# Reworked layer-bias fold at the end of the attention phase, final normalisation moved from VectorE to GpSimd, and a reordered expert-phase prologue

A Trainium2 kernel in raw Bass, reviewed for correctness before it was run.

## The reference

~~~python
import numpy as np
import jax
import jax.numpy as jnp
def _softmax(x, axis=-1):
    return jax.nn.softmax(x, axis=axis)
def _gelu(x):
    return jax.nn.gelu(x, approximate=True)
def _silu(x):
    return jax.nn.silu(x)
def _sigmoid(x):
    return jax.nn.sigmoid(x)
def _layernorm(x, axis=-1, eps=1e-05):
    m = jnp.mean(x, axis=axis, keepdims=True)
    v = jnp.var(x, axis=axis, keepdims=True)
    return (x - m) / jnp.sqrt(v + eps)
def _scatter_add(tgt, idx, src, axis=0):
    return tgt.at[idx].add(src)
def _segment_sum(src, seg, n):
    return jax.ops.segment_sum(src, seg, n)
kernel_name = 'mk_sandwich_d1_jaxref_r8_c86aa6'
def setup_inputs(seed: int=0):
    np.random.seed(seed)
    _w = jnp.asarray
    def _L0_attn_setup():
        import jax, jax.numpy as jnp
        import numpy as np
        NUM_HEADS = 16
        EPS = 1e-05
        key = jax.random.key(seed)
        k1, k2, k3 = jax.random.split(key, 3)
        b, n, d = (2, 256, 128)
        x = jax.random.normal(k1, (b, n, d), dtype=jnp.float32)
        wqkv = jax.random.normal(k2, (d, 3 * d), dtype=jnp.float32) * (1.0 / np.sqrt(d))
        wo = jax.random.normal(k3, (d, d), dtype=jnp.float32) * (1.0 / np.sqrt(d))
        return {'x': x, 'wqkv': wqkv, 'wo': wo}
    _L0_attn_in = _L0_attn_setup()
    def _L0_ffn_setup():
        import jax, jax.numpy as jnp
        import numpy as np
        L, E, H, F, K = (4, 4, 128, 512, 2)
        B, S = (4, 256)
        EPS = 1e-05
        def _moe_layer(x, rw, rb, g, b, w1, b1, w2, b2):
            logits = jnp.einsum('bsh,he->bse', x, rw) + rb
            probs = jax.nn.softmax(logits, axis=-1)
            vals, idx = jax.lax.top_k(probs, K)
            vals = vals / vals.sum(axis=-1, keepdims=True)
            mu = x.mean(axis=-1, keepdims=True)
            xc = x - mu
            xhat = xc * jax.lax.rsqrt((xc * xc).mean(axis=-1, keepdims=True) + EPS)
            xe = xhat[None] * g[:, None, None, :] + b[:, None, None, :]
            h = jax.nn.gelu(jnp.einsum('ebsh,ehf->ebsf', xe, w1) + b1[:, None, None, :], approximate=False)
            y = jnp.einsum('ebsf,efh->ebsh', h, w2) + b2[:, None, None, :]
            expert_out = x[None] + y
            comb = jnp.einsum('bsk,bske->bse', vals, jax.nn.one_hot(idx, E, dtype=x.dtype))
            return jnp.einsum('bse,ebsh->bsh', comb, expert_out)
        key = jax.random.key(seed)
        ks = jax.random.split(key, 4)
        return {'hidden_states': jax.random.normal(ks[0], (B, S, H), jnp.float32), 'router_w': 0.02 * jax.random.normal(ks[1], (L, H, E), jnp.float32), 'router_b': jnp.zeros((L, E), jnp.float32), 'ln_g': jnp.ones((L, E, H), jnp.float32), 'ln_b': jnp.zeros((L, E, H), jnp.float32), 'w1': 0.02 * jax.random.normal(ks[2], (L, E, H, F), jnp.float32), 'b1': jnp.zeros((L, E, F), jnp.float32), 'w2': 0.02 * jax.random.normal(ks[3], (L, E, F, H), jnp.float32), 'b2': jnp.zeros((L, E, H), jnp.float32)}
    _L0_ffn_in = _L0_ffn_setup()
    _d = {'L0_attn_x': _L0_attn_in['x'], 'L0_attn_wqkv': _L0_attn_in['wqkv'], 'L0_attn_wo': _L0_attn_in['wo'], 'L0_ffn_router_w': _L0_ffn_in['router_w'], 'L0_ffn_router_b': _L0_ffn_in['router_b'], 'L0_ffn_ln_g': _L0_ffn_in['ln_g'], 'L0_ffn_ln_b': _L0_ffn_in['ln_b'], 'L0_ffn_w1': _L0_ffn_in['w1'], 'L0_ffn_b1': _L0_ffn_in['b1'], 'L0_ffn_w2': _L0_ffn_in['w2'], 'L0_ffn_b2': _L0_ffn_in['b2']}
    _x0 = _d['L0_attn_x']
    _d['L0_attn_x'] = jax.random.normal(jax.random.fold_in(jax.random.key(seed), 1), (32, 256, 128), dtype=_x0.dtype)
    del _x0
    return _d
def reference(L0_attn_x, L0_attn_wqkv, L0_attn_wo, L0_ffn_router_w, L0_ffn_router_b, L0_ffn_ln_g, L0_ffn_ln_b, L0_ffn_w1, L0_ffn_b1, L0_ffn_w2, L0_ffn_b2):
    def _L0_attn_ref(x, wqkv, wo):
        import jax, jax.numpy as jnp
        import numpy as np
        NUM_HEADS = 16
        EPS = 1e-05
        b, n, d = x.shape
        h = NUM_HEADS
        hd = d // h
        qkv = x @ wqkv
        q, k, v = jnp.split(qkv, 3, axis=-1)
        q = jax.nn.relu(q)
        k = jax.nn.relu(k)
        split_heads = lambda t: t.reshape(b, n, h, hd).transpose(0, 2, 1, 3)
        q, k, v = (split_heads(q), split_heads(k), split_heads(v))
        kv = jnp.cumsum(k[..., :, None] * v[..., None, :], axis=2)
        num = jnp.einsum('bhnd,bhnde->bhne', q, kv)
        k_sum = jnp.cumsum(k, axis=2)
        den = jnp.einsum('bhnd,bhnd->bhn', q, k_sum)[..., None] + EPS
        y = num / den
        y = y.transpose(0, 2, 1, 3).reshape(b, n, d)
        return y @ wo
    def _L0_ffn_ref(hidden_states, router_w, router_b, ln_g, ln_b, w1, b1, w2, b2):
        import jax, jax.numpy as jnp
        import numpy as np
        L, E, H, F, K = (4, 4, 128, 512, 2)
        B, S = (4, 256)
        EPS = 1e-05
        def _moe_layer(x, rw, rb, g, b, w1, b1, w2, b2):
            logits = jnp.einsum('bsh,he->bse', x, rw) + rb
            probs = jax.nn.softmax(logits, axis=-1)
            vals, idx = jax.lax.top_k(probs, K)
            vals = vals / vals.sum(axis=-1, keepdims=True)
            mu = x.mean(axis=-1, keepdims=True)
            xc = x - mu
            xhat = xc * jax.lax.rsqrt((xc * xc).mean(axis=-1, keepdims=True) + EPS)
            xe = xhat[None] * g[:, None, None, :] + b[:, None, None, :]
            h = jax.nn.gelu(jnp.einsum('ebsh,ehf->ebsf', xe, w1) + b1[:, None, None, :], approximate=False)
            y = jnp.einsum('ebsf,efh->ebsh', h, w2) + b2[:, None, None, :]
            expert_out = x[None] + y
            comb = jnp.einsum('bsk,bske->bse', vals, jax.nn.one_hot(idx, E, dtype=x.dtype))
            return jnp.einsum('bse,ebsh->bsh', comb, expert_out)
        x = hidden_states
        for l in range(L):
            x = _moe_layer(x, router_w[l], router_b[l], ln_g[l], ln_b[l], w1[l], b1[l], w2[l], b2[l])
        return x
    x = L0_attn_x
    x = x + _layernorm(_L0_attn_ref(_layernorm(x, axis=-1), L0_attn_wqkv, L0_attn_wo), axis=-1)
    x = x + _layernorm(_L0_ffn_ref(_layernorm(x, axis=-1), L0_ffn_router_w, L0_ffn_router_b, L0_ffn_ln_g, L0_ffn_ln_b, L0_ffn_w1, L0_ffn_b1, L0_ffn_w2, L0_ffn_b2), axis=-1)
    return x
_drawn_inputs = setup_inputs
def setup_inputs(seed=0):
    import zlib
    import numpy as np
    out = dict(_drawn_inputs(seed))
    spreads = {'L0_ffn_router_b': (0.0, 0.1),
     'L0_ffn_ln_g': (1.0, 0.6),
     'L0_ffn_ln_b': (0.0, 0.8),
     'L0_ffn_b1': (0.0, 0.535),
     'L0_ffn_b2': (0.0, 0.1)}
    factors = {}
    for name, (base, spread) in spreads.items():
        noise = np.random.default_rng([zlib.crc32(name.encode()), seed]).standard_normal(out[name].shape)
        drawn = base * np.exp(spread * noise) if base else spread * noise
        out[name] = jnp.asarray(drawn.astype(out[name].dtype))
    for name, factor in factors.items():
        out[name] = (out[name] * factor).astype(out[name].dtype)
    return out
~~~

## The kernel before

This version passed the check below.

Parts that the change does not touch are left out, as marked.

~~~python
import concourse.bass as bass
from concourse import mybir
from contextlib import ExitStack
F32 = mybir.dt.float32
F32R = mybir.dt.float32r
ALU = mybir.AluOpType
ACT = mybir.ActivationFunctionType
AX = mybir.AxisListType
ds = bass.ds
P = 128
BATCH, SEQ, D = 32, 256, 128
TOKENS = BATCH * SEQ
TILE = 512
NT = TOKENS // TILE
NB = TILE // P
HEADS, HD = 16, 8
G = 4
J = HEADS // G
R = 2
JR = HEADS // R
C = 64
PRIOR = SEQ // C - 1
L, E, F, FC = 4, 4, 512, 4
K = E * FC
EPS = 1e-5
TINY, NEVER = 1.2e-38, 3.0e38
BANKS = 4
PAIRS = 4
LEAD = 2 * PAIRS
def sandwich_kernel(nc, x, wqkv, wo, router_w, router_b, ln_g, ln_b, w1, b1, w2, b2, out):
    ctx = ExitStack()
    with ctx:
        def sb(name, shape, dt=F32, to=ctx):
            return to.enter_context(nc.sbuf_tensor(name, shape, dt))
        def sem(name):
            return ctx.enter_context(nc.semaphore(name))
# ... lines 37 to 47 left out
        rb = sb("rb", [P, L * E])
        onesf = sb("onesf", [P, P])
        order = sb("order", [P, E * E])
        half = sb("half", [P, NB])
        epsc = sb("epsc", [P, NB])
        LNG, LNB, B2 = 64, 80, 96
        s_wqkv, s_small, s_w1, s_w2 = sem("wqkv_in"), sem("small_in"), sem("w1_in"), sem("w2_in")
        s_pool0, s_pool1, s_pool2 = sem("pool_memset"), sem("pool_select"), sem("pool_bd")
        s_const = sem("constants_done")
        s_cols_ps, s_cols, s_b1_ps, s_b1f = sem("cols_psum"), sem("cols_ready"), sem("b1_psum"), sem("b1f_ready")
        s_whi, s_w1all = sem("router_high"), sem("w1_all_in")
        s_rwp = sem("router_split")
        s_alone = sem("wait_alone")
        s_x = sem("x_in")
        a_bn, a_mv, a_rs, a_ve, a_xn = sem("a_bn"), sem("a_mv"), sem("a_rstd"), sem("a_ve"), sem("a_xn")
        a_xT_ps, a_xT = sem("a_xT_psum"), sem("a_xT")
        a_q_ps, a_q, a_qx = sem("a_q_psum"), sem("a_q"), sem("a_q_spread")
        a_k_ps, a_k = sem("a_k_psum"), sem("a_k")
        a_kvtok_ps, a_kv = sem("a_kv_tokens_psum"), sem("a_kv_tokens")
# ... lines 67 to 80 left out
        with att:
            def asb(name, shape, dt=F32):
                return sb(name, shape, dt, att)
            def aps(name):
                return att.enter_context(nc.psum_tensor(name, [P, 512], F32))
# ... lines 86 to 99 left out
            VX = J * (D + HD)
# ... lines 101 to 104 left out
            sc = [asb(f"sc{i}", [P, HEADS * C]) for i in range(2)]
            w1all = asb("w1all", [P, (L - 1) * E * F])
            den, yT = asb("den", [P, TILE]), asb("yT", [P, TILE])
            rec = asb("rec", [P, TILE])
            o_sb, on = asb("o_sb", [P, TILE]), asb("on", [P, TILE])
            ps_s = [[aps(f"ps_s{n}{r}") for r in range(R)] for n in range(2)]
            ps_num = [aps(f"ps_num{c}") for c in range(2)]
            ps_a, ps_b = aps("ps_a"), aps("ps_b")
            by_seq = (ps_b, ps_a)
            def own_heads(buf, b):
                v = buf[:, b, :].rearrange("p (j n) -> p j n", j=J)[:, :, 0:D]
                return v.rearrange("p j (g x) -> p j g x", g=G)[:, :, :, 0:HD]
            block = att.enter_context(nc.Block())
            @block.sync
            def _(sp):
                sp.dma_start(blocks(x1[:, 0:TILE]), x_t[0]).then_inc(s_x, 16)
                sp.dma_start(wqkv_sb[:], wqkv).then_inc(s_wqkv, 16)
                sp.dma_start(wo_sb[:], wo).then_inc(s_wqkv, 16)
                with sp.Fori(1, NT) as t:
                    sp.wait_ge(s_x, t * 16)
                    sp.dma_start(blocks(x1[:, ds(t * TILE, TILE)]), x_t[ds(t, 1)].rearrange("o p b d -> p (o b) d")).then_inc(s_x, 16)
                sp.dma_start(rows[0:64, :], b1.rearrange("l e (c p) -> (l e c) p", p=P)).then_inc(s_small, 16)
                sp.dma_start(rows[LNG:LNG + 16, :], ln_g.rearrange("l e h -> (l e) h")).then_inc(s_small, 16)
                sp.dma_start(rows[LNB:LNB + 16, :], ln_b.rearrange("l e h -> (l e) h")).then_inc(s_small, 16)
                sp.dma_start(rows[B2:B2 + 16, :], b2.rearrange("l e h -> (l e) h")).then_inc(s_small, 16)
                sp.dma_start(rw[:].rearrange("h (l e) -> h l e", l=L), router_w.rearrange("l h e -> h l e")).then_inc(s_small, 16)
                sp.dma_start(rb[:], router_b.rearrange("l e -> (l e)").partition_broadcast(P)).then_inc(s_small, 16)
                for l in range(1, L):
                    sp.dma_start(w1all[:, (l - 1) * E * F:l * E * F].rearrange("h (e f) -> h e f", e=E),
                                 w1[l].rearrange("e h f -> h e f")).then_inc(s_w1all, 16)
                sp.dma_start(w1s[:].rearrange("h (e f) -> h e f", e=E), w1[0].rearrange("e h f -> h e f")).then_inc(s_w1, 16)
                for e in range(E):
                    sp.dma_start(blocks(w2s[:, e * F:(e + 1) * F]),
                                 w2[0, e].rearrange("(c p) h -> p c h", p=P)).then_inc(s_w2, 16)
            @block.gpsimd
            def _(pool):
                g = nc.gpsimd
                g.memset(ident[:], 0.0)
# ... lines 143 to 173 left out
            def _(dve):
# ... lines 175 to 290 left out
                    body(q * 2, 0, True, True, q * 6 - 1)
                    body(q * 2 + 1, 1, True, True, q * 6 + 2)
                body(NT - 2, 0, True, True, 3 * NT - 7)
                body(NT - 1, 1, True, False, 3 * NT - 4)
                divide(NT - 1)
                o_stats(NT - 1, 3 * NT - 2)
                make_x1(NT - 1, 3 * NT - 2)
                x1_stats(NT - 1, 3 * NT - 1)
                make_u(NT - 1, 3 * NT - 1)
                dve.wait_ge(s_b1_ps, 1)
                v.tensor_copy(cs[:], ps_s[0][0][:, 64:80])
                v.tensor_tensor(b1f[:], ps_s[0][0][:, 0:64], cols[:, 0:64], ALU.add).then_inc(s_b1f, 1)
            @block.scalar
            def _(act):
                a = nc.scalar
                def copy_o(t):
                    act.wait_ge(a_o_ps, t + 1)
                    if not isinstance(t, int) or t > 0:
                        act.wait_ge(a_on, t)
                    a.activation(o_sb[:], ps_b[:], ACT.Identity).then_inc(a_o, 1)
                def spread_q(par, heads):
                    for j in heads:
                        last = a.activation(qx[par][:, j, :], qT[par][:], ACT.Identity, scale=jmask[:, j:j + 1])
                    return last
                def evacuate(t, par):
                    act.wait_ge(a_xT_ps, t + 1)
                    a.activation(xnT[:], ps_a[:], ACT.Identity).then_inc(a_xT, 1)
                    act.wait_ge(a_q_ps, t + 1)
                    a.activation(qT[par][:], ps_b[:], ACT.Relu).then_inc(a_q, 1)
                    act.wait_ge(a_k_ps, t + 1)
                    a.activation(kT[par][:], ps_a[:], ACT.Relu).then_inc(a_k, 1)
                    act.wait_ge(a_q, t + 1)
                    spread_q(par, range(3))
# ... lines 324 to 333 left out
                    if not isinstance(t, int) or t > 0:
                        act.wait_ge(a_rec, t)
                    a.activation(den[:], ps_a[:], ACT.Identity, bias=epsc[:, 0:1]).then_inc(a_den, 1)
                act.wait_ge(s_pool2, 1)
                evacuate(0, 0)
                evacuate(1, 1)
                with act.Fori(1, NT // 2) as q:
                    copy_o(q * 2 - 2)
                    evacuate(q * 2, 0)
                    copy_o(q * 2 - 1)
                    evacuate(q * 2 + 1, 1)
                copy_o(NT - 2)
                copy_o(NT - 1)
                act.wait_ge(s_cols_ps, 1)
                a.activation(cols[:], ps_a[:, 0:112], ACT.Identity).then_inc(s_cols, 1)
            @block.tensor
            def _(pe):
                mm = nc.tensor.matmul
                def blk(b):
                    return slice(b * P, (b + 1) * P)
                def transposes(t):
                    pe.wait_ge(a_xn, t + 1)
                    if not isinstance(t, int) or t > 0:
                        pe.wait_ge(a_den, t)
                    for b in range(NB):
                        last = nc.tensor.transpose(ps_a[:, blk(b)], xn[:, blk(b)], ident[:])
                    last.then_inc(a_xT_ps, 1)
                def qk(t):
                    if not isinstance(t, int) or t > 1:
                        pe.wait_ge(a_o, t - 1)
                    pe.wait_ge(a_xT, t + 1)
                    mm(ps_b[:], wqkv_sb[:, 0:D], xnT[:], start=True, stop=True).then_inc(a_q_ps, 1)
                    mm(ps_a[:], wqkv_sb[:, D:2 * D], xnT[:], start=True, stop=True).then_inc(a_k_ps, 1)
                def kv_tokens(t):
                    for s in range(2):
                        pe.wait_ge(a_k if s else a_q, t + 1)
                        for b in range(2):
                            last = mm(by_seq[s][:, b * 2 * D:(b + 1) * 2 * D], xnT[:, blk(2 * s + b)], wqkv_sb[:, D:3 * D],
                                      start=True, stop=True)
                        last.then_inc(a_kvtok_ps, 1)
                def states(t, par):
                    for s in range(2):
                        pe.wait_ge(a_kv, t * 2 + s + 1)
                        def product(k, b, rows, **kw):
                            moving = own_heads(vx[par], 2 * s + b).rearrange("p j g e -> p g j e")[0:rows]
                            out = by_seq[s][:, k * D:(k + 1) * D].rearrange("p (g j e) -> p g j e", g=G, j=J)
# ... lines 380 to 450 left out
                    if nxt:
                        denominator(t + 1)
                body(0, 0, False, True)
                body(1, 1, True, True)
                with pe.Fori(1, NT // 2 - 1) as q:
                    body(q * 2, 0, True, True)
                    body(q * 2 + 1, 1, True, True)
                body(NT - 2, 0, True, True)
                body(NT - 1, 1, True, False)
                project(NT - 1)
                pe.wait_ge(s_small, 6 * 16)
                pe.wait_ge(a_den, NT)
                nc.tensor.transpose(ps_a[:, 0:112], rows[:], ident[0:112, 0:112]).then_inc(s_cols_ps, 1)
                pe.wait_ge(s_cols, 1)
                pe.wait_ge(s_w1all, (L - 1) * 16)
                pe.wait_ge(s_w1, 16)
                for n in range(L * E):
                    weights, at = (w1s, n * F) if n < E else (w1all, (n - E) * F)
                    for c in range(FC):
                        mm(ps_s[0][0][:, n * FC + c:n * FC + c + 1], weights[:, at + c * P:at + (c + 1) * P],
                           cols[:, LNB + n:LNB + n + 1], start=True, stop=True)
                mm(ps_s[0][0][:, 64:80], onesf[:], rw[:], start=True, stop=True).then_inc(s_b1_ps, 1)
        s1 = sem("hidden_psum")
        gel = sem("gelu_done")
        hi = sem("hidden_high")
        lo = sem("hidden_rest")
        s2 = sem("second_done")
        yev = sem("y_read")
        yadd = sem("y_partly_summed")
        zfin = sem("y_summed")
        yT_ps, upd = sem("y_token_major_psum"), sem("u_updated")
# ... lines 482 to 486 left out
        LINKS = 11
# ... lines 488 to 492 left out
        comb_rows = nc.dram_tensor("comb_rows", [2, E * TILE], F32).ap()
        exp = ExitStack()
        with exp:
            def esb(name, shape, dt=F32):
                return sb(name, shape, dt, exp)
            def eps(name):
                return exp.enter_context(nc.psum_tensor(name, [P, 512], F32))
# ... lines 500 to 502 left out
            hh = [esb(f"hh{n}", [P, 2 * TILE], F32R) for n in range(PAIRS)]
            hl = [esb(f"hl{n}", [P, 2 * TILE], F32R) for n in range(PAIRS)]
            xTh = [esb(f"xTh{n}", [P, TILE], F32R) for n in range(2)]
            xTl = [esb(f"xTl{n}", [P, TILE], F32R) for n in range(2)]
            xh = esb("xh", [P, TILE])
            bn, mv = esb("pbn", [P, NB, 6]), esb("pmv", [P, NB, 2])
            ve, rs, sd = esb("pve", [P, NB]), esb("prs", [P, NB]), esb("psd", [P, NB])
            fbn, fmv = esb("fbn", [P, NB, 6]), esb("fmv", [P, NB, 2])
            fve, frs = esb("fve", [P, NB]), esb("frs", [P, NB])
            fn, fo = esb("fn", [P, TILE]), [esb(f"fo{n}", [P, TILE]) for n in range(2)]
            lg, t1, t2, t3, lgf = (esb(n, [P, NB, E]) for n in ("lg", "t1", "t2", "t3", "lgf"))
            dd, cc = esb("dd", [P, NB, E, E]), esb("cc", [P, NB, E, E])
            rank, first, top2, second_first, signed, shift = (
                esb(n, [P, NB, E]) for n in ("rank", "first", "top2", "second_first", "signed", "shift"))
            ndiff, th = esb("ndiff", [P, NB]), esb("th", [P, NB])
            comb = esb("comb", [P, E, NB])
            csum = [esb(f"csum{n}", [P, NB]) for n in range(2)]
            combT = esb("combT", [E * NB, P])
            cb = [esb(f"cb{n}", [P, E, TILE]) for n in range(2)]
# ... lines 522 to 527 left out
            LG, CT = slice(0, NB * 2 * E), slice(128, 256)
# ... lines 529 to 546 left out
            def _(sp):
                def spread(n, par):
# ... lines 549 to 551 left out
                    sp.wait_ge(zfin, n)
                    sp.dma_start(cb[par][:].rearrange("p e n -> p (e n)"), comb_rows[par].partition_broadcast(P)).then_inc(p_bc, 16)
                def step(l, t, par, start=False, end=False, fin=False, nxt=True):
                    i = l * NT + t
                    if nxt:
                        spread(i + 1, 1 - par)
                    if start and not isinstance(l, int):
                        sp.wait_ge(c1, l * E + E)
                        sp.wait_ge(c2, l * E + E)
                        for e in range(E):
                            sp.dma_start(w1s[:, e * F:(e + 1) * F], w1[ds(l + 1, 1), e].rearrange("o h f -> (o h) f")).then_inc(s_w1, 16)
                            sp.dma_start(blocks(w2s[:, e * F:(e + 1) * F]),
                                         w2[ds(l + 1, 1), e].rearrange("o (c p) h -> p (o c) h", p=P)).then_inc(s_w2, 16)
                    if fin:
                        sp.wait_ge(f_o, t)
                        sp.dma_start(out_t[ds(t - 1, 1)].rearrange("o p b d -> p (o b) d"), blocks(fo[1 - par][:])).then_inc(f_out[1 - par], 16)
                sp.sem_inc(f_out[0], 16)
                sp.sem_inc(f_out[1], 16)
                sp.wait_ge(s_zero, 1)
                spread(0, 0)
                steps(sp, step)
                sp.wait_ge(f_o, NT)
                sp.dma_start(out_t[NT - 1], blocks(fo[1][:])).then_inc(f_out[1], 16)
                sp.wait_ge(f_out[0], NT // 2 * 16 + 16)
                sp.wait_ge(f_out[1], NT // 2 * 16 + 16)
            @block.gpsimd
            def _(pool):
                g = nc.gpsimd
                def prepare(n):
                    pool.wait_ge(p_mv, n + 1)
                    g.tensor_tensor(ve[:], mv[:, :, 1], epsc[:], ALU.add).then_inc(p_ve, 1)
                    pool.wait_ge(p_ve, n + 1)
                    g.tensor_tensor(rs[:], ve[:], half[:], ALU.pow).then_inc(p_rs, 1)
                    pool.wait_ge(p_rs, n + 1)
                    g.tensor_tensor(sd[:], ve[:], rs[:], ALU.mult).then_inc(p_sd, 1)
                def finish(t):
                    pool.wait_ge(f_mv, t + 1)
                    g.tensor_tensor(fve[:], fmv[:, :, 1], epsc[:], ALU.add).then_inc(f_ve, 1)
                    pool.wait_ge(f_ve, t + 1)
                    g.tensor_tensor(frs[:], fve[:], half[:], ALU.pow).then_inc(f_rs, 1)
                def step(l, t, par, start=False, end=False, fin=False, nxt=True):
                    i = l * NT + t
                    if nxt:
                        prepare(i + 1)
                    if fin:
                        finish(t - 1)
                prepare(0)
                steps(pool, step)
                finish(NT - 1)
            @block.scalar
            def _(act):
                a = nc.scalar
                def gelu(i, k):
                    act.wait_ge(s1, i * K + k + 1)
                    if k % 2 == 0:
                        act.wait_ge(lo, i * (K // 2) + k // 2 + 1)
                    a.activation(hg[k // 2 % PAIRS][:, k % 2 * TILE:(k % 2 + 1) * TILE], ps_h[k % BANKS][:], ACT.Gelu,
                                 bias=b1c[:, k:k + 1]).then_inc(gel, 1)
                def high(i, j):
                    act.wait_ge(gel, i * K + 2 * j + 2 + BANKS)
                    act.wait_ge(s2, i * (K // 2) + j + 1)
                    a.activation(hh[j % PAIRS][:], hg[j % PAIRS][:], ACT.Identity).then_inc(hi, 1)
                def prep_x(n, par):
                    act.wait_ge(p_xT_ps, n + 1)
                    a.activation(xTh[par][:], ps_t[:], ACT.Identity).then_inc(p_xhi, 1)
                def prep_tanh(n):
                    act.wait_ge(p_nd, n + 1)
                    a.activation(th[:], ndiff[:], ACT.Tanh, scale=-0.5).then_inc(p_th, 1)
                def prep_combT(n):
                    act.wait_ge(p_cT_ps, n + 1)
                    if not isinstance(n, int) or n > 0:
                        act.wait_ge(p_cw, n * 16)
                    a.activation(combT[:], ps_r[0:E * NB, CT], ACT.Identity).then_inc(p_cT, 1)
                def split_w1(l, e):
                    a.activation(w1h[:, e * F:(e + 1) * F], w1s[:, e * F:(e + 1) * F], ACT.Identity,
                                 scale=cols[:, ds(l * E + e + LNG, 1)]).then_inc(c1h, 1)
                def split_w2(e):
                    a.activation(w2h[:, e * F:(e + 1) * F], w2s[:, e * F:(e + 1) * F], ACT.Identity).then_inc(c2h, 1)
                def layer_bias(l):
                    a.activation(b1c[:], b1f[:, ds(l * K, K)], ACT.Identity).then_inc(s_bias, 1)
                    act.wait_ge(s_bias, l + 1)
                def step(l, t, par, start=False, end=False, fin=False, nxt=True):
                    i = l * NT + t
                    for j in range(K // 2):
# ... lines 636 to 639 left out
                        elif nxt:
                            if end:
                                act.wait_ge(gel, i * K + K + BANKS).then_inc(s_alone, 1)
                                layer_bias(l + 1)
                            gelu(i + 1, 0)
# ... lines 645 to 651 left out
                        if end and j % 2 == 1:
                            e = j // 2
                            if e == 0:
                                act.wait_ge(s_w1, (l + 1) * (E * 16) + 16)
                            act.wait_ge(s1, i * K + (e + 1) * FC).then_inc(s_alone, 1)
                            split_w1(l + 1, e)
                        if end and j in (5, 7):
# ... lines 659 to 661 left out
                            act.wait_ge(s2, i * (K // 2) + 2 * e + 2 + PAIRS)
                            split_w2(e)
                        if start and j in (1, 3):
                            e = j // 2 + 2
                            act.wait_ge(s2, i * (K // 2) + j // 2 * 2 - 2 + PAIRS)
                            split_w2(e)
                act.sem_inc(gel, BANKS)
                act.wait_ge(s_w1, 16)
                act.wait_ge(s_w2, E * 16)
                for e in range(E):
                    split_w1(0, e)
                prep_x(0, 0)
                split_w2(0)
                split_w2(1)
                prep_tanh(0)
                layer_bias(0)
                gelu(0, 0)
                gelu(0, 1)
                steps(act, step)
            @block.vector
            def _(dve):
                v = nc.vector
                def rest(i, j):
                    dve.wait_ge(hi, i * (K // 2) + j + 1)
                    n = j % PAIRS
                    v.tensor_tensor(hl[n][:], hg[n][:], hh[n][:].bitcast(F32), ALU.subtract).then_inc(lo, 1)
                def combine(n, e, par, bcol, pairs, reads, adds):
                    dve.wait_ge(s2, pairs)
                    if e:
                        dve.wait_ge(zfin if e == 1 else yadd, adds)
                    if e == 0:
                        dve.wait_ge(p_bc, n * 16 + 16)
                    v.scalar_tensor_tensor(acc[par][:] if e == 0 else z[:], ps_y[e % 2][:], cols[:, ds(bcol + e, 1)],
                                           cb[par][:, e, :], ALU.add, ALU.mult).then_inc(yev, 1)
                    if e:
                        dve.wait_ge(yev, reads)
                        v.tensor_tensor(acc[par][:], acc[par][:], z[:], ALU.add).then_inc(zfin if e == E - 1 else yadd, 1)
                def update(i, tp, par):
                    dve.wait_ge(yT_ps, i + 1)
                    for b in range(NB):
                        ub = u[:, ds(tp * TILE + b * P, P)]
                        last = v.scalar_tensor_tensor(ub, ub, csum[par][:, b:b + 1], ps_t[:, b * P:(b + 1) * P], ALU.mult, ALU.add)
                    last.then_inc(upd, 1)
                def prep_stats(t, n):
                    for b in range(NB):
                        last = v.bn_stats(bn[:, b, :], u[:, ds(t * TILE + b * P, P)])
                    last.then_inc(p_bn, 1)
                def prep_aggr(n):
                    dve.wait_ge(p_bn, n + 1).then_inc(s_alone, 1)
                    for b in range(NB):
                        last = v.bn_aggr(mv[:, b, :], bn[:, b, :])
# ... lines 713 to 719 left out
                def prep_rest(n, par):
                    dve.wait_ge(p_xhi, n + 1)
                    v.tensor_tensor(xTl[par][:], ps_t[:], xTh[par][:].bitcast(F32), ALU.subtract).then_inc(p_xlo, 1)
                def over_blocks(ap):
                    return ap.unsqueeze(1).to_broadcast([P, NB, E])
# ... lines 725 to 728 left out
                def router_logits(l, n):
# ... lines 730 to 733 left out
                    link(n, 1)
                    v.tensor_tensor(t1[:], lg[:], over_experts(sd[:]), ALU.mult).then_inc(p_link, 1)
                    link(n, 2)
                    v.tensor_tensor(t3[:], t1[:], t2[:], ALU.add).then_inc(p_link, 1)
                    link(n, 3)
                    v.tensor_tensor(lgf[:], t3[:], over_blocks(rb[:, ds(l * E, E)]), ALU.add).then_inc(p_link, 1)
                def router_rank(n):
                    link(n, 4)
                    v.tensor_tensor(dd[:], lgf[:].unsqueeze(2).to_broadcast([P, NB, E, E]),
                                    lgf[:].unsqueeze(3).to_broadcast([P, NB, E, E]), ALU.subtract).then_inc(p_link, 1)
                    link(n, 5)
                    v.tensor_tensor(cc[:].rearrange("p b e f -> p b (e f)"), dd[:].rearrange("p b e f -> p b (e f)"),
                                    order[:].unsqueeze(1).to_broadcast([P, NB, E * E]), ALU.is_ge).then_inc(p_link, 1)
                    link(n, 6)
                    v.reduce_sum(rank[:], cc[:], axis=AX.X).then_inc(p_link, 1)
                    link(n, 7)
                    v.tensor_scalar(first[:], rank[:], 0.0, None, ALU.is_equal)
                    v.tensor_scalar(top2[:], rank[:], 2.0, 0.5, ALU.is_lt, ALU.mult).then_inc(p_link, 1)
                def router_difference(n):
                    link(n, 8)
                    v.scalar_tensor_tensor(second_first[:], rank[:], 1.0, first[:], ALU.is_equal, ALU.subtract).then_inc(p_link, 1)
                    link(n, 9)
                    v.tensor_tensor(signed[:], second_first[:], lgf[:], ALU.mult).then_inc(p_link, 1)
                    link(n, 10)
                    v.reduce_sum(ndiff[:], signed[:], axis=AX.X).then_inc(p_nd, 1)
                def router_shares(n, par):
                    dve.wait_ge(p_th, n + 1)
                    v.scalar_tensor_tensor(shift[:], second_first[:], -0.5, over_experts(th[:]), ALU.mult, ALU.mult).then_inc(p_link, 1)
                    link(n, 11)
                    v.tensor_tensor(comb[:].rearrange("p e b -> p b e"), shift[:], top2[:], ALU.add).then_inc(p_comb, 1)
                    dve.wait_ge(p_comb, n + 1)
                    v.reduce_sum(csum[par][:], comb[:].rearrange("p e b -> p b e"), axis=AX.X).then_inc(p_sum, 1)
                def rest_w1(l, e, n):
                    dve.wait_ge(c1h, n)
                    v.scalar_tensor_tensor(w1l[:, e * F:(e + 1) * F], w1s[:, e * F:(e + 1) * F], cols[:, ds(l * E + e + LNG, 1)],
                                           w1h[:, e * F:(e + 1) * F].bitcast(F32), ALU.mult, ALU.subtract).then_inc(c1, 1)
                def rest_w2(e, n):
                    dve.wait_ge(c2h, n)
                    v.tensor_tensor(w2l[:, e * F:(e + 1) * F], w2s[:, e * F:(e + 1) * F],
                                    w2h[:, e * F:(e + 1) * F].bitcast(F32), ALU.subtract).then_inc(c2, 1)
                def finish_stats(t, i):
                    dve.wait_ge(upd, i + 1).then_inc(s_alone, 1)
                    for b in range(NB):
                        last = v.bn_stats(fbn[:, b, :], u[:, ds(t * TILE + b * P, P)])
                    last.then_inc(f_bn, 1)
                    dve.wait_ge(f_bn, t + 1).then_inc(s_alone, 1)
                    for b in range(NB):
                        last = v.bn_aggr(fmv[:, b, :], fbn[:, b, :])
                    last.then_inc(f_mv, 1)
                def finish_sum(t, par):
                    dve.wait_ge(f_rs, t + 1)
                    for b in range(NB):
                        last = v.tensor_scalar(fn[:, b * P:(b + 1) * P], u[:, ds(t * TILE + b * P, P)], fmv[:, b, 0:1],
                                               frs[:, b:b + 1], ALU.subtract, ALU.mult)
                    last.then_inc(f_n, 1)
                    dve.wait_ge(f_n, t + 1)
                    dve.wait_ge(f_out[par], t // 2 * 16 + 16)
                    v.tensor_tensor(fo[par][:], fn[:], x1[:, ds(t * TILE, TILE)], ALU.add).then_inc(f_o, 1)
                def combine_before(i, e, par):
                    bcol = (i + NT - 1) // NT * E + B2 - E
                    combine(None, e, par, bcol, i * (K // 2) - 6 + 2 * e + PAIRS, i * E + e - 1, i * 2 + e - 1)
                def step(l, t, par, start=False, end=False, fin=False, nxt=True):
                    i = l * NT + t
                    tp = (i + NT - 1) % NT
                    tn, ln = (0, l + 1) if end else (t + 1, l)
                    for j in range(K // 2):
                        rest(i, j)
# ... lines 801 to 811 left out
                            prep_rest(i + 1, 1 - par)
                        if j == 5:
                            combine(i, 0, par, l * E + B2, i * (K // 2) + 2 + PAIRS, None, None)
                            if nxt:
                                router_logits(ln, i + 1)
                        if j == 6:
                            if nxt:
                                router_rank(i + 1)
                                router_difference(i + 1)
                            update(i, tp, 1 - par)
                            if fin:
                                finish_stats(t - 1, i)
                        if j == 7:
                            combine(i, 1, par, l * E + B2, i * (K // 2) + 4 + PAIRS, i * E + 4, i + 1)
                            if nxt:
                                router_shares(i + 1, 1 - par)
                            if fin:
                                finish_sum(t - 1, 1 - par)
                        if end and j % 2 == 1:
                            rest_w1(l + 1, j // 2, l * E + E + j // 2 + 1)
                        if end and j in (5, 7):
                            rest_w2((j - 5) // 2, l * E + E + (j - 5) // 2 + 1)
                        if start and j in (1, 3):
                            rest_w2(j // 2 + 2, l * E + j // 2 + 3)
                dve.sem_inc(lo, PAIRS)
                dve.sem_inc(yadd, 1)
                rwv = rw[:].rearrange("p (l e) -> p l e", l=L)
                rpv = rwp[:].rearrange("p (l h e) -> p l h e", l=L, h=2)
                v.tensor_copy(rpv[:, :, 0, :], rwv).then_inc(s_whi, 1)
                dve.wait_ge(s_whi, 1)
                v.tensor_tensor(rpv[:, :, 1, :], rwv, rpv[:, :, 0, :].bitcast(F32), ALU.subtract).then_inc(s_rwp, 1)
                prep_stats(0, 0)
                prep_aggr(0)
                v.memset(acc[1][:], 0.0)
                v.memset(cb[1][:, 2:4, :], 0.0)
                v.memset(csum[1][:], 1.0)
                v.memset(ps_y[0][:], 0.0)
                v.memset(ps_y[1][:], 0.0).then_inc(s_zero, 1)
                for e in range(E):
                    rest_w1(0, e, e + 1)
                prep_norm(0, 0)
                prep_rest(0, 0)
                rest_w2(0, 1)
                rest_w2(1, 2)
                router_logits(0, 0)
                router_rank(0)
                router_difference(0)
                router_shares(0, 0)
                dve.wait_ge(s_zero, 1)
                steps(dve, step)
                i = L * NT
                combine_before(i, 2, 1)
                combine_before(i, 3, 1)
                update(i, NT - 1, 1)
                finish_stats(NT - 1, i)
                finish_sum(NT - 1, 1)
            @block.tensor
            def _(pe):
                mm = nc.tensor.matmul
                def blk(b):
                    return slice(b * P, (b + 1) * P)
                def first(i, k, par):
                    n = k % BANKS
                    if k == 0:
                        pe.wait_ge(p_xlo, i + 1)
# ... lines 877 to 879 left out
                    mm(ps_h[n][:], w1h[:, c], xTl[par][:], start=False, stop=False)
                    mm(ps_h[n][:], w1l[:, c], xTh[par][:], start=False, stop=True).then_inc(s1, 1)
                def second(i, k):
                    e = k // FC
# ... lines 884 to 915 left out
                def prep_combT(n):
                    pe.wait_ge(p_comb, n + 1)
                    nc.tensor.transpose(ps_r[0:E * NB, CT], comb[:].rearrange("p e b -> p (e b)"), ident[:]).then_inc(p_cT_ps, 1)
                def step(l, t, par, start=False, end=False, fin=False, nxt=True):
                    i = l * NT + t
                    ln = l + 1 if end else l
                    for k in range(K):
                        if k == 0:
                            pe.wait_ge(c1, l * E + E)
                            pe.wait_ge(c2, l * E + 2)
                        if start and k in (2 * FC, 3 * FC):
                            pe.wait_ge(c2, l * E + k // FC + 1)
                        if k < K - LEAD:
                            first(i, k + LEAD, par)
                        elif nxt:
                            k1 = k + LEAD - K
                            if end and k1 % FC == 0:
                                pe.wait_ge(c1, l * E + E + k1 // FC + 1)
                            first(i + 1, k1, 1 - par)
                        second(i, k)
# ... lines 936 to 939 left out
                            prep_logits(ln, i + 1, 1 - par)
                        if k == 6:
                            y_tokens(i, 1 - par)
                        if k == 12 and nxt:
                            prep_combT(i + 1)
                pe.sem_inc(s2, PAIRS)
                prep_x(0)
                pe.wait_ge(s_rwp, 1)
                prep_logits(0, 0, 0)
                prep_combT(0)
                pe.wait_ge(c1, E)
                for k in range(LEAD):
                    first(0, k, 0)
                steps(pe, step)
                y_tokens(L * NT, 1)
_INS = ['L0_attn_x', 'L0_attn_wqkv', 'L0_attn_wo', 'L0_ffn_router_w', 'L0_ffn_router_b', 'L0_ffn_ln_g', 'L0_ffn_ln_b',
        'L0_ffn_w1', 'L0_ffn_b1', 'L0_ffn_w2', 'L0_ffn_b2']
_OUT = (BATCH, SEQ, D)
def kernel(**inputs):
    import numpy as _np
    import concourse.bacc as _bacc
    from concourse import mybir as _mybir
# ... lines 962 to 964 left out
    for name in _INS:
        a = _np.ascontiguousarray(inputs[name])
        arrays[f"in_{name}_dram"] = a
        args.append(nc.dram_tensor(f"in_{name}_dram", a.shape, _mybir.dt.from_np(a.dtype), kind="ExternalInput").ap())
    args.append(nc.dram_tensor("out_0_dram", _OUT, F32, kind="ExternalOutput").ap())
# ... lines 970 to 973 left out
~~~

## The change

The fold of `ln_b` through `w1` becomes four wide row matmuls per layer, each with a broadcast stationary column. ScalarE then copies each result out and four transposes turn it back into columns, replacing 64 one-column matmuls. The router column sums and the transpose of `rows` move ahead of the last projection so that they overlap it. In the last layer the updated tile goes to a double-buffered `fu`, and GpSimd normalises it and adds the residual, which takes that work off VectorE. The expert prologue is interleaved so that the first hidden matmuls no longer wait for all four experts' weights to be split, and GpSimd does some of the zero fills.

~~~diff
--- before.py
+++ after.py
@@ -53,9 +53,10 @@
         LNG, LNB, B2 = 64, 80, 96
         s_wqkv, s_small, s_w1, s_w2 = sem("wqkv_in"), sem("small_in"), sem("w1_in"), sem("w2_in")
         s_pool0, s_pool1, s_pool2 = sem("pool_memset"), sem("pool_select"), sem("pool_bd")
         s_const = sem("constants_done")
-        s_cols_ps, s_cols, s_b1_ps, s_b1f = sem("cols_psum"), sem("cols_ready"), sem("b1_psum"), sem("b1f_ready")
+        s_cols_ps, s_cols = sem("cols_psum"), sem("cols_ready")
+        s_b1rows_ps, s_b1rows, s_b1_ps = sem("b1_rows_psum"), sem("b1_rows"), sem("b1_psum")
         s_whi, s_w1all = sem("router_high"), sem("w1_all_in")
         s_rwp = sem("router_split")
         s_alone = sem("wait_alone")
         s_x = sem("x_in")
@@ -110,8 +111,10 @@
             ps_s = [[aps(f"ps_s{n}{r}") for r in range(R)] for n in range(2)]
             ps_num = [aps(f"ps_num{c}") for c in range(2)]
             ps_a, ps_b = aps("ps_a"), aps("ps_b")
             by_seq = (ps_b, ps_a)
+            ps_b1 = ps_s[0] + ps_s[1]
+            b1_rows = qx[0]
             def own_heads(buf, b):
                 v = buf[:, b, :].rearrange("p (j n) -> p j n", j=J)[:, :, 0:D]
                 return v.rearrange("p j (g x) -> p j g x", g=G)[:, :, :, 0:HD]
             block = att.enter_context(nc.Block())
@@ -296,11 +299,14 @@
                 o_stats(NT - 1, 3 * NT - 2)
                 make_x1(NT - 1, 3 * NT - 2)
                 x1_stats(NT - 1, 3 * NT - 1)
                 make_u(NT - 1, 3 * NT - 1)
-                dve.wait_ge(s_b1_ps, 1)
-                v.tensor_copy(cs[:], ps_s[0][0][:, 64:80])
-                v.tensor_tensor(b1f[:], ps_s[0][0][:, 0:64], cols[:, 0:64], ALU.add).then_inc(s_b1f, 1)
+                for l in range(L):
+                    dve.wait_ge(s_b1_ps, l + 1)
+                    c = slice(l * K, (l + 1) * K)
+                    v.tensor_tensor(b1f[:, c].rearrange("p (e c) -> p c e", e=E),
+                                    ps_b1[l][:].rearrange("p (c e x) -> p c e x", c=FC, e=E)[:, :, :, 0],
+                                    cols[:, c].rearrange("p (e c) -> p c e", e=E), ALU.add)
             @block.scalar
             def _(act):
                 a = nc.scalar
                 def copy_o(t):
@@ -342,11 +348,15 @@
                     evacuate(q * 2, 0)
                     copy_o(q * 2 - 1)
                     evacuate(q * 2 + 1, 1)
                 copy_o(NT - 2)
-                copy_o(NT - 1)
                 act.wait_ge(s_cols_ps, 1)
                 a.activation(cols[:], ps_a[:, 0:112], ACT.Identity).then_inc(s_cols, 1)
+                a.activation(cs[:], ps_a[:, P:P + L * E], ACT.Identity)
+                copy_o(NT - 1)
+                for l in range(L):
+                    act.wait_ge(s_b1rows_ps, l + 1)
+                    a.activation(b1_rows[:, l, :], ps_b1[l][:], ACT.Identity).then_inc(s_b1rows, 1)
             @block.tensor
             def _(pe):
                 mm = nc.tensor.matmul
                 def blk(b):
@@ -456,21 +466,29 @@
                     body(q * 2, 0, True, True)
                     body(q * 2 + 1, 1, True, True)
                 body(NT - 2, 0, True, True)
                 body(NT - 1, 1, True, False)
-                project(NT - 1)
                 pe.wait_ge(s_small, 6 * 16)
                 pe.wait_ge(a_den, NT)
-                nc.tensor.transpose(ps_a[:, 0:112], rows[:], ident[0:112, 0:112]).then_inc(s_cols_ps, 1)
+                nc.tensor.transpose(ps_a[:, 0:112], rows[:], ident[0:112, 0:112])
+                mm(ps_a[:, P:P + L * E], onesf[:], rw[:], start=True, stop=True).then_inc(s_cols_ps, 1)
+                project(NT - 1)
                 pe.wait_ge(s_cols, 1)
-                pe.wait_ge(s_w1all, (L - 1) * 16)
                 pe.wait_ge(s_w1, 16)
-                for n in range(L * E):
-                    weights, at = (w1s, n * F) if n < E else (w1all, (n - E) * F)
+                for l in range(L):
+                    if l == 1:
+                        pe.wait_ge(s_w1all, (L - 1) * 16)
+                    for e in range(E):
+                        n = l * E + e
+                        weights, at = (w1s, n * F) if l == 0 else (w1all, (n - E) * F)
+                        last = mm(ps_b1[l][32 * e:32 * e + 32, :], cols[:, LNB + n:LNB + n + 1].to_broadcast([P, 32]),
+                                  weights[:, at:at + F], start=True, stop=True)
+                    last.then_inc(s_b1rows_ps, 1)
+                for l in range(L):
+                    pe.wait_ge(s_b1rows, l + 1)
                     for c in range(FC):
-                        mm(ps_s[0][0][:, n * FC + c:n * FC + c + 1], weights[:, at + c * P:at + (c + 1) * P],
-                           cols[:, LNB + n:LNB + n + 1], start=True, stop=True)
-                mm(ps_s[0][0][:, 64:80], onesf[:], rw[:], start=True, stop=True).then_inc(s_b1_ps, 1)
+                        last = nc.tensor.transpose(ps_b1[l][:, blk(c)], b1_rows[:, l, blk(c)], ident[:])
+                    last.then_inc(s_b1_ps, 1)
         s1 = sem("hidden_psum")
         gel = sem("gelu_done")
         hi = sem("hidden_high")
         lo = sem("hidden_rest")
@@ -508,8 +526,9 @@
             bn, mv = esb("pbn", [P, NB, 6]), esb("pmv", [P, NB, 2])
             ve, rs, sd = esb("pve", [P, NB]), esb("prs", [P, NB]), esb("psd", [P, NB])
             fbn, fmv = esb("fbn", [P, NB, 6]), esb("fmv", [P, NB, 2])
             fve, frs = esb("fve", [P, NB]), esb("frs", [P, NB])
+            fu = [esb(f"fu{n}", [P, TILE]) for n in range(2)]
             fn, fo = esb("fn", [P, TILE]), [esb(f"fo{n}", [P, TILE]) for n in range(2)]
             lg, t1, t2, t3, lgf = (esb(n, [P, NB, E]) for n in ("lg", "t1", "t2", "t3", "lgf"))
             dd, cc = esb("dd", [P, NB, E, E]), esb("cc", [P, NB, E, E])
             rank, first, top2, second_first, signed, shift = (
@@ -566,9 +585,9 @@
                         sp.wait_ge(f_o, t)
                         sp.dma_start(out_t[ds(t - 1, 1)].rearrange("o p b d -> p (o b) d"), blocks(fo[1 - par][:])).then_inc(f_out[1 - par], 16)
                 sp.sem_inc(f_out[0], 16)
                 sp.sem_inc(f_out[1], 16)
-                sp.wait_ge(s_zero, 1)
+                sp.wait_ge(s_zero, 2)
                 spread(0, 0)
                 steps(sp, step)
                 sp.wait_ge(f_o, NT)
                 sp.dma_start(out_t[NT - 1], blocks(fo[1][:])).then_inc(f_out[1], 16)
@@ -583,22 +602,33 @@
                     pool.wait_ge(p_ve, n + 1)
                     g.tensor_tensor(rs[:], ve[:], half[:], ALU.pow).then_inc(p_rs, 1)
                     pool.wait_ge(p_rs, n + 1)
                     g.tensor_tensor(sd[:], ve[:], rs[:], ALU.mult).then_inc(p_sd, 1)
-                def finish(t):
+                def finish(t, par):
                     pool.wait_ge(f_mv, t + 1)
                     g.tensor_tensor(fve[:], fmv[:, :, 1], epsc[:], ALU.add).then_inc(f_ve, 1)
                     pool.wait_ge(f_ve, t + 1)
                     g.tensor_tensor(frs[:], fve[:], half[:], ALU.pow).then_inc(f_rs, 1)
+                    pool.wait_ge(f_rs, t + 1).then_inc(s_alone, 1)
+                    for b in range(NB):
+                        last = g.tensor_scalar(fn[:, b * P:(b + 1) * P], fu[par][:, b * P:(b + 1) * P], fmv[:, b, 0:1],
+                                               frs[:, b:b + 1], ALU.subtract, ALU.mult)
+                    last.then_inc(f_n, 1)
+                    pool.wait_ge(f_n, t + 1)
+                    pool.wait_ge(f_out[par], t // 2 * 16 + 16)
+                    g.tensor_tensor(fo[par][:], fn[:], x1[:, ds(t * TILE, TILE)], ALU.add).then_inc(f_o, 1)
                 def step(l, t, par, start=False, end=False, fin=False, nxt=True):
                     i = l * NT + t
                     if nxt:
                         prepare(i + 1)
                     if fin:
-                        finish(t - 1)
+                        finish(t - 1, 1 - par)
+                g.memset(cb[1][:, 2:4, :], 0.0)
+                g.memset(csum[1][:], 1.0)
+                g.memset(acc[1][:], 0.0).then_inc(s_zero, 1)
                 prepare(0)
                 steps(pool, step)
-                finish(NT - 1)
+                finish(NT - 1, 1)
             @block.scalar
             def _(act):
                 a = nc.scalar
                 def gelu(i, k):
@@ -667,17 +697,19 @@
                             split_w2(e)
                 act.sem_inc(gel, BANKS)
                 act.wait_ge(s_w1, 16)
                 act.wait_ge(s_w2, E * 16)
-                for e in range(E):
-                    split_w1(0, e)
+                split_w1(0, 0)
+                split_w1(0, 1)
+                layer_bias(0)
                 prep_x(0, 0)
+                split_w1(0, 2)
+                split_w1(0, 3)
+                gelu(0, 0)
+                gelu(0, 1)
                 split_w2(0)
                 split_w2(1)
                 prep_tanh(0)
-                layer_bias(0)
-                gelu(0, 0)
-                gelu(0, 1)
                 steps(act, step)
             @block.vector
             def _(dve):
                 v = nc.vector
@@ -695,13 +727,13 @@
                                            cb[par][:, e, :], ALU.add, ALU.mult).then_inc(yev, 1)
                     if e:
                         dve.wait_ge(yev, reads)
                         v.tensor_tensor(acc[par][:], acc[par][:], z[:], ALU.add).then_inc(zfin if e == E - 1 else yadd, 1)
-                def update(i, tp, par):
+                def update(i, tp, par, fin=False):
                     dve.wait_ge(yT_ps, i + 1)
                     for b in range(NB):
                         ub = u[:, ds(tp * TILE + b * P, P)]
-                        last = v.scalar_tensor_tensor(ub, ub, csum[par][:, b:b + 1], ps_t[:, b * P:(b + 1) * P], ALU.mult, ALU.add)
+                        last = v.scalar_tensor_tensor(fu[par][:, b * P:(b + 1) * P] if fin else ub, ub, csum[par][:, b:b + 1], ps_t[:, b * P:(b + 1) * P], ALU.mult, ALU.add)
                     last.then_inc(upd, 1)
                 def prep_stats(t, n):
                     for b in range(NB):
                         last = v.bn_stats(bn[:, b, :], u[:, ds(t * TILE + b * P, P)])
@@ -770,26 +802,19 @@
                 def rest_w2(e, n):
                     dve.wait_ge(c2h, n)
                     v.tensor_tensor(w2l[:, e * F:(e + 1) * F], w2s[:, e * F:(e + 1) * F],
                                     w2h[:, e * F:(e + 1) * F].bitcast(F32), ALU.subtract).then_inc(c2, 1)
-                def finish_stats(t, i):
+                def finish_stats(t, i, par):
                     dve.wait_ge(upd, i + 1).then_inc(s_alone, 1)
                     for b in range(NB):
-                        last = v.bn_stats(fbn[:, b, :], u[:, ds(t * TILE + b * P, P)])
+                        last = v.bn_stats(fbn[:, b, :], fu[par][:, b * P:(b + 1) * P])
                     last.then_inc(f_bn, 1)
+                    if not isinstance(t, int) or t > 0:
+                        dve.wait_ge(f_n, t).then_inc(s_alone, 1)
                     dve.wait_ge(f_bn, t + 1).then_inc(s_alone, 1)
                     for b in range(NB):
                         last = v.bn_aggr(fmv[:, b, :], fbn[:, b, :])
                     last.then_inc(f_mv, 1)
-                def finish_sum(t, par):
-                    dve.wait_ge(f_rs, t + 1)
-                    for b in range(NB):
-                        last = v.tensor_scalar(fn[:, b * P:(b + 1) * P], u[:, ds(t * TILE + b * P, P)], fmv[:, b, 0:1],
-                                               frs[:, b:b + 1], ALU.subtract, ALU.mult)
-                    last.then_inc(f_n, 1)
-                    dve.wait_ge(f_n, t + 1)
-                    dve.wait_ge(f_out[par], t // 2 * 16 + 16)
-                    v.tensor_tensor(fo[par][:], fn[:], x1[:, ds(t * TILE, TILE)], ALU.add).then_inc(f_o, 1)
                 def combine_before(i, e, par):
                     bcol = (i + NT - 1) // NT * E + B2 - E
                     combine(None, e, par, bcol, i * (K // 2) - 6 + 2 * e + PAIRS, i * E + e - 1, i * 2 + e - 1)
                 def step(l, t, par, start=False, end=False, fin=False, nxt=True):
@@ -817,17 +842,15 @@
                         if j == 6:
                             if nxt:
                                 router_rank(i + 1)
                                 router_difference(i + 1)
-                            update(i, tp, 1 - par)
+                            update(i, tp, 1 - par, fin)
                             if fin:
-                                finish_stats(t - 1, i)
+                                finish_stats(t - 1, i, 1 - par)
                         if j == 7:
                             combine(i, 1, par, l * E + B2, i * (K // 2) + 4 + PAIRS, i * E + 4, i + 1)
                             if nxt:
                                 router_shares(i + 1, 1 - par)
-                            if fin:
-                                finish_sum(t - 1, 1 - par)
                         if end and j % 2 == 1:
                             rest_w1(l + 1, j // 2, l * E + E + j // 2 + 1)
                         if end and j in (5, 7):
                             rest_w2((j - 5) // 2, l * E + E + (j - 5) // 2 + 1)
@@ -841,31 +864,29 @@
                 dve.wait_ge(s_whi, 1)
                 v.tensor_tensor(rpv[:, :, 1, :], rwv, rpv[:, :, 0, :].bitcast(F32), ALU.subtract).then_inc(s_rwp, 1)
                 prep_stats(0, 0)
                 prep_aggr(0)
-                v.memset(acc[1][:], 0.0)
-                v.memset(cb[1][:, 2:4, :], 0.0)
-                v.memset(csum[1][:], 1.0)
                 v.memset(ps_y[0][:], 0.0)
                 v.memset(ps_y[1][:], 0.0).then_inc(s_zero, 1)
-                for e in range(E):
-                    rest_w1(0, e, e + 1)
+                rest_w1(0, 0, 1)
                 prep_norm(0, 0)
+                rest_w1(0, 1, 2)
                 prep_rest(0, 0)
-                rest_w2(0, 1)
-                rest_w2(1, 2)
+                rest_w1(0, 2, 3)
+                rest_w1(0, 3, 4)
                 router_logits(0, 0)
                 router_rank(0)
                 router_difference(0)
+                rest_w2(0, 1)
+                rest_w2(1, 2)
                 router_shares(0, 0)
-                dve.wait_ge(s_zero, 1)
+                dve.wait_ge(s_zero, 2)
                 steps(dve, step)
                 i = L * NT
                 combine_before(i, 2, 1)
                 combine_before(i, 3, 1)
-                update(i, NT - 1, 1)
-                finish_stats(NT - 1, i)
-                finish_sum(NT - 1, 1)
+                update(i, NT - 1, 1, True)
+                finish_stats(NT - 1, i, 1)
             @block.tensor
             def _(pe):
                 mm = nc.tensor.matmul
                 def blk(b):
@@ -945,12 +966,13 @@
                 pe.sem_inc(s2, PAIRS)
                 prep_x(0)
                 pe.wait_ge(s_rwp, 1)
                 prep_logits(0, 0, 0)
+                for k in range(LEAD):
+                    if k % FC == 0:
+                        pe.wait_ge(c1, k // FC + 1)
+                    first(0, k, 0)
                 prep_combT(0)
-                pe.wait_ge(c1, E)
-                for k in range(LEAD):
-                    first(0, k, 0)
                 steps(pe, step)
                 y_tokens(L * NT, 1)
 _INS = ['L0_attn_x', 'L0_attn_wqkv', 'L0_attn_wo', 'L0_ffn_router_w', 'L0_ffn_router_b', 'L0_ffn_ln_g', 'L0_ffn_ln_b',
         'L0_ffn_w1', 'L0_ffn_b1', 'L0_ffn_w2', 'L0_ffn_b2']
~~~

## The check

The check is the build for the chip, then a run in the instruction-level simulator with its race detector on. The run must end, and the outputs must be finite and agree with the reference within bounds. The ways it can end:

A. it passes
B. a data race: two accesses to the same memory (SBUF, PSUM or DRAM) that nothing orders, a PSUM bank conflict among them
C. a semaphore race: a wait that different increments can meet, or an increment or clear that is not ordered with a wait and can change what the wait sees
D. deadlock or hang: instructions wait on each other for ever, whether the build finds the cycle, the simulator stops, or the run times out
E. NaN or inf turns up in an output or on the way
F. wrong values: finite, but they differ from the reference by more than the check allows
G. a read of memory that was never written or still holds another tile's data, or an access out of bounds
H. the build refuses the kernel: no space, an operand or instruction that the hardware rules do not allow, or a check of the builder such as low-precision accumulation
I. the chip stops the program with an error

## The review, before the run

**`fu`, `fmv`, `fn`, `fo` (last layer).**
- `update(..., fin)` on VectorE writes `fu[1-par]` for tile t-1. `finish_stats` and GpSimd's `finish(t-1, 1-par)` read the same slot.
- The slot is written again two tiles later. Before that, `finish_stats` of the tile in between runs `dve.wait_ge(f_n, t)`, so GpSimd's read of the older tile is complete.
- The same wait precedes `bn_aggr` into `fmv`, so GpSimd's reads of the old statistics are complete.
- `fbn` is rewritten only after `dve.wait_ge(upd, i + 1)`. That increment comes from an instruction later than the previous `bn_aggr`.
- `fn` is rewritten only after the `f_ve` and `f_rs` waits, which follow the previous add on GpSimd.
- `fo[par]` keeps its `f_out[par]` threshold `t // 2 * 16 + 16`. The final total is 16 + 8·16 = 144, the value SP waits for.
- The final tile is 15, so parity 1 matches `finish(NT - 1, 1)` and `fo[1]`.
- There is no cycle. `f_n` for tile t-2 needs only the previous step's `f_mv` and DMAs that SP issued earlier.
- Nothing later reads last-layer `u`, so leaving it stale is harmless.

**Bias fold.**
- Four row matmuls fill all 128 partitions of `ps_b1[l]`. After the transposes, column c·128 + 32e + x holds expert e, chunk c.
- The `(c e x)` view at x = 0 and the `(e c) -> c e` views of `b1f` and `cols` agree with k = e·FC + c.
- Each bank passes PE → ScalarE (`s_b1rows_ps`) → PE (`s_b1rows`) → VectorE (`s_b1_ps`). Each semaphore reaches 4, and while one engine reads a bank PE is in another.
- The old scores in all four banks must have been evacuated before the last numerator matmuls, which precede this code in PE order.
- `b1_rows = qx[0]` was last used for tile NT-2, whose PE reads are earlier. The `qx[par][:, j, :]` indexing with JR = 8 covers the four 512-wide rows needed.
- Output partitions 32e reach 96, a legal column tile per the Trainium skill's TensorE page. The 32-wide head groups in `vx` suggest the attention code already uses it.

**`ps_a`, `ps_b`, `cs`.**
- `a_den >= NT` frees `ps_a`, as it does for `transposes` in the steady state.
- The `onesf` matmul with `start=True` clears bits, not data, so columns 0:112 survive.
- ScalarE does `cols` and `cs` before `copy_o(NT-1)`, while PE does the transpose before `project(NT-1)`, so there is no circular wait.
- `cs` and `b1f` cross to the next phase at the Block boundary, as `b1f` did before; no visible line waited on `s_b1f`.

**`s_zero`.** There are two increments in all and both waits ask for 2, so each wait needs both. SP and VectorE touch `cb[1]`, `csum[1]` and `acc[1]` only after it.

**Prologue order.**
- PE now issues `first(0, 0..7)` before `prep_combT(0)`. Bank reuse for k = 7 should need `gel >= 8`, that is `gelu(0,3)`, which ScalarE runs inside step 0.
- ScalarE's own `prep_combT(0)` must come after that gelu. Those lines are hidden. The line count fits `high`, two gelus, then three two-line `prep_*` branches, which is safe even at j = 0. Placed ahead of the gelus, it would deadlock.
- `c1 >= k // FC + 1` matches the per-expert `rest_w1` order. `prep_tanh(0)` needs `router_difference(0)`, whose logits PE issues before the first matmuls.

**SBUF space.** `fu` adds 4 KiB per partition. My count of the expert phase is:
- `x1` and `u`: 64 KiB
- `w1s`, `w2s` and the four splits: 48 KiB
- `hg`, `hh`, `hl`: 48 KiB
- `cb`: 16 KiB
- `xTh`, `xTl`, `xh`: 10 KiB
- `fn`, `fo`: 6 KiB
- `acc`, `z`: 6 KiB
- small tensors: about 5 KiB

That is about 203 KiB, or 207 KiB with `fu`, against about 208 usable per the skill's SBUF page. It fits, but narrowly.

**Numerics.** The fold appears to stay in fp32, and the GpSimd operations are the same arithmetic as before.

**Least trust:** the SBUF margin, then ScalarE's hidden place for `prep_combT(0)`.

Chances: A 73%, B 6%, C 2%, D 6%, E 1%, F 3%, G 1%, H 7%, I 1%.
Forecast: A.

## The result

The version passed the check.

## Which parts matter

Each of these was run through the same check:

- the change without its part at lines 587 to 674 (from `def finish(t):`) of the kernel before: deadlocked ("DeadlockException: Deadlock detected! / simulate(): machine quiescent with 34 timeline(s) still parked — deadlock: /   core 0 I-2392: parked on SemWait { wait: SyncWait { sync_type: semaphore, id: 190, ant_name: Some("step_before_ready"), wait_mode: sem_ge_imm, wait_value: Some(2), wait_reg: None }, receive_overhead_ns: 0 }")

## Why

The version passed, so the build, race detector and comparison all held with the whole change in place. One part was also run left out, and it points to one dependency.

**`s_zero`.** The increments are on VectorE (`v.memset(ps_y[1][:], 0.0).then_inc(s_zero, 1)`) and on GpSimd (`g.memset(acc[1][:], 0.0).then_inc(s_zero, 1)`). SP waits for 2 before `spread(0, 0)`, and VectorE waits for 2 before `steps(dve, step)`.
- Without the change's part at lines 587 to 674 the GpSimd fills and their increment are gone, so by the printed code the count can reach only 1. The run ended with a wait parked on `step_before_ready` with value 2.
- The declaration that gives that name is left out. The value 2 and the missing increment make `s_zero` the natural reading.
- In code order, SP's wait stands before `spread(0, 0)` and VectorE's before `steps`. The increment they lack would stand on GpSimd before `prepare(0)`. The message does not say which engine the parked instruction belongs to.
- That part also holds `finish` and some of the ScalarE prologue, so the run does not test those separately. With the old `finish`, `f_n` and `f_o` would have had no incrementer either.

**`fu`, `fmv`, `fn`.** For tile t, `update` writes `fu[t % 2]`, last used for tile t-2.
- `finish_stats` of tile t-1 already ran `dve.wait_ge(f_n, t)` with its own t, which is t-1 here. GpSimd had therefore finished reading `fu` and `fmv` for tiles 0 to t-2.
- The same wait comes before `bn_aggr` rewrites `fmv`. Without it GpSimd could still be reading the old `fmv`, at least in the last two tiles, where no `prepare` stands between, which would be a race (not run).
- `fo[par]` keeps the `f_out[par]` threshold, now on GpSimd.

**Bias banks.** Each `ps_b1[l]` goes PE, ScalarE, PE, VectorE, through `s_b1rows_ps`, `s_b1rows` and `s_b1_ps`.
- After the transposes, column c·128 + 32e + x holds chunk c of expert e. The view `"p (c e x) -> p c e x"` at x = 0 picks that out.
- A view in `(e c x)` order would have mixed experts and chunks, giving finite wrong biases (not run).
- VectorE's read of `cols` is ordered because PE waits on `s_cols` before the row matmuls.

**`ps_a`.** The transpose fills columns 0:112 and the `onesf` matmul columns 128:144 of the same bank. A `start=True` matmul clears bits, not data. One `s_cols_ps` increment follows both, and ScalarE reads both parts after it.

**Prologue.** `first(0, 0)` needs `c1 >= 1` and `p_xlo`.
- ScalarE runs `split_w1(0, 0)`, `split_w1(0, 1)`, `layer_bias(0)` and `prep_x(0, 0)` before `gelu(0, 0)`. VectorE runs `rest_w1` 0 and 1 before `prep_rest`. The order is acyclic.
- Placing `gelu(0, 0)` before `prep_x(0, 0)` would have closed a cycle. ScalarE would wait on `s1` from PE, PE on `p_xlo` from VectorE, and VectorE on `p_xhi` from ScalarE (not run).
- ScalarE's place for `prep_combT(0)` in the step is left out. The pass settles that it does not block.

**Space.** The pass settles that `fu` fits; the exact margin is not shown.

## On a chip

The row matmuls use a stationary operand broadcast with `to_broadcast([P, 32])`, and nothing shown measures an fp32 zero-step stationary read on a chip. By the skill's SBUF page, a GpSimd instruction that reads SBUF contends with a VectorE instruction that has two SBUF inputs, so whether moving the final normalisation saves time also remains open.

## The review in hindsight

The review forecast a pass, and that was right. The deciding work was following each reuse to a wait: `dve.wait_ge(f_n, t)` for `fu` and `fmv`, and the count of two `s_zero` increments against waits for 2. It said "each wait needs both", and the left-out run agrees, since a wait for 2 stayed parked when GpSimd's increment was gone.

Its two named doubts, the SBUF margin and the left-out place of ScalarE's `prep_combT(0)`, were fair and could not be closed from the printed lines. The second was an inference from a line count. The pass now settles both.

One step was thin. The prologue was checked mainly for bank reuse and `prep_combT`, and the full cross-engine chain from `split_w1(0, 0)` through `prep_rest(0, 0)` to `gelu(0, 0)` was not written out. The printed lines allow most of it (`prep_norm` and PE's `prep_x` are left out), and the pass shows that it holds.

## What to carry to other kernels

When a fill or a computation moves to another engine, recount every increment on the semaphores it feeds and check each wait against the new count. Here a run without GpSimd's increment, among other lines, ended in a deadlock with a wait for 2 still parked.

For a double buffer handed between engines, name the wait that shows the consumer finished two trips ago, and check that it also covers the single-buffered statistics beside it. When a prologue is reordered, write each engine's new sequence out and follow every wait back through the increments that meet it, looking for a chain that returns to a later instruction of the same engine.
